# A change to a kernel

A Trainium2 kernel in raw Bass. Each change is traced through the code before it is run; then its result is given, and at the end why.

## The inputs

From the reference program:

~~~python
kernel_name = 'mk_seq_preln_d1_jaxref_r4_aff5db'
_drawn_inputs = setup_inputs
def setup_inputs(seed: int=0):
    np.random.seed(seed)
    _w = jnp.asarray
    def _L0_attn_setup():
        import jax, jax.numpy as jnp
        import numpy as np
        WINDOW = 16
        B, S, E, H = (2, 512, 256, 16)
        HD = E // H
        def _blocked_mask(seq_len: int) -> jnp.ndarray:
            i = jnp.arange(seq_len)[:, None]
            j = jnp.arange(seq_len)[None, :]
            return (j <= i) & (j >= i - WINDOW)
        key = jax.random.key(seed)
        k1, k2, k3, k4, k5, k6 = jax.random.split(key, 6)
        input_embeddings = jax.random.normal(k1, (B, S, E), dtype=jnp.float32)
        token_ids = jax.random.randint(k2, (B, S), 0, 8000, dtype=jnp.int64)
        in_proj_weight = jax.random.normal(k3, (3 * E, E), dtype=jnp.float32) * 0.02
        in_proj_bias = jax.random.normal(k4, (3 * E,), dtype=jnp.float32) * 0.02
        out_proj_weight = jax.random.normal(k5, (E, E), dtype=jnp.float32) * 0.02
        out_proj_bias = jax.random.normal(k6, (E,), dtype=jnp.float32) * 0.02
        return {'input_embeddings': input_embeddings, 'token_ids': token_ids, 'in_proj_weight': in_proj_weight, 'in_proj_bias': in_proj_bias, 'out_proj_weight': out_proj_weight, 'out_proj_bias': out_proj_bias}
    _L0_attn_in = _L0_attn_setup()
    def _L0_ffn_setup():
        import jax, jax.numpy as jnp
        import numpy as np
        D_MODEL = 256
        key = jax.random.key(seed)
        k_x, k_w, k_a1, k_a2 = jax.random.split(key, 4)
        x = jax.random.normal(k_x, (4, 512, D_MODEL), dtype=jnp.float32)
        weight = jax.random.normal(k_w, (D_MODEL, D_MODEL), dtype=jnp.float32) * 0.02
        aux_weight1 = jax.random.normal(k_a1, (D_MODEL, D_MODEL), dtype=jnp.float32) * 0.02
        aux_weight2 = jax.random.normal(k_a2, (D_MODEL, D_MODEL), dtype=jnp.float32) * 0.02
        bias = jnp.zeros((D_MODEL,), dtype=jnp.float32)
        return {'x': x, 'weight': weight, 'aux_weight1': aux_weight1, 'aux_weight2': aux_weight2, 'bias': bias}
    _L0_ffn_in = _L0_ffn_setup()
    _d = {'L0_attn_input_embeddings': _L0_attn_in['input_embeddings'], 'L0_attn_token_ids': _L0_attn_in['token_ids'], 'L0_attn_in_proj_weight': _L0_attn_in['in_proj_weight'], 'L0_attn_in_proj_bias': _L0_attn_in['in_proj_bias'], 'L0_attn_out_proj_weight': _L0_attn_in['out_proj_weight'], 'L0_attn_out_proj_bias': _L0_attn_in['out_proj_bias'], 'L0_ffn_weight': _L0_ffn_in['weight'], 'L0_ffn_aux_weight1': _L0_ffn_in['aux_weight1'], 'L0_ffn_aux_weight2': _L0_ffn_in['aux_weight2'], 'L0_ffn_bias': _L0_ffn_in['bias']}
    _x0 = _d['L0_attn_input_embeddings']
    _d['L0_attn_input_embeddings'] = jax.random.normal(jax.random.fold_in(jax.random.key(seed), 1), (4, 2048, 256), dtype=_x0.dtype)
    del _x0
    return _d
def setup_inputs(seed=0):
    import zlib
    import numpy as np
    out = dict(_drawn_inputs(seed))
    spreads = {'L0_ffn_bias': (0.0, 2.0)}
    factors = {'L0_attn_in_proj_weight': 8.0,
     'L0_attn_in_proj_bias': 8.0,
     'L0_attn_out_proj_weight': 8.0,
     'L0_attn_out_proj_bias': 12.593,
     'L0_ffn_weight': 8.0,
     'L0_ffn_aux_weight1': 8.0,
     'L0_ffn_aux_weight2': 8.0}
    for name, (base, spread) in spreads.items():
        noise = np.random.default_rng([zlib.crc32(name.encode()), seed]).standard_normal(out[name].shape)
        drawn = base * np.exp(spread * noise) if base else spread * noise
        out[name] = jnp.asarray(drawn.astype(out[name].dtype))
    for name, factor in factors.items():
        out[name] = (out[name] * factor).astype(out[name].dtype)
    return out
~~~

## The kernel

This version passes the check below. Parts that the changes do not touch are left out, as marked.

~~~python
from collections import namedtuple
from contextlib import ExitStack
from itertools import count
import concourse.bass as bass
from concourse import mybir
F32 = mybir.dt.float32
BF16 = mybir.dt.bfloat16
F16 = mybir.dt.float16
I32 = mybir.dt.int32
ALU = mybir.AluOpType
ACT = mybir.ActivationFunctionType
AX = mybir.AxisListType
P = 128
BATCH, SEQ, EMB, HEADS = 4, 2048, 256, 16
HD = EMB // HEADS
WINDOW = 16
EPS = 1e-5
CHUNK = 512
CPB = SEQ // CHUNK
NCH = BATCH * CPB
TPC = CHUNK // P
HALVES = EMB // P
KBS = SEQ // P
HG = 4
PAIRS = BATCH * HALVES
# ... lines 26 to 31 left out
FAST_K = (0, 1, 0)
FAST_DOT = len(FAST_Q) * HD
FAST_ROWS = FAST_DOT + 1
HALF_P = P // 2
PASS_HEADS = HEADS // HALVES
QUADS = PASS_HEADS // 2
KEYS = HALF_P
KBLOCKS = SEQ // KEYS
KPC = CHUNK // KEYS
# ... lines 41 to 62 left out
FAST_BAND = KEYS + WINDOW
# ... lines 64 to 71 left out
def bass_preln_layer(nc, x, w_qkv_t, b_qk, b_v, b_v_sides, w_o_t, b_o, w1_t, a1_t, a2, b_f, out):
    q_parts = nc.dram_tensor("q_parts", (PAIRS, 2, P, SEQ), F16, kind="Internal").ap()
    k_parts = nc.dram_tensor("k_parts", (PAIRS, 2, P, SEQ), F16, kind="Internal").ap()
    guard_keys = nc.dram_tensor("guard_keys", (1, HEADS // 2, SEQ), F16, kind="Internal").ap()
    row_inverse = nc.dram_tensor("row_inverse", (HEADS, CHUNK), F32, kind="Internal").ap()
    q_exact = nc.dram_tensor("q_exact", (PAIRS, PARTS, P, SEQ), BF16, kind="Internal").ap()
    k_exact = nc.dram_tensor("k_exact", (PAIRS, PARTS, P, SEQ), BF16, kind="Internal").ap()
    row_guards = nc.dram_tensor("row_guards", (PAIRS, PARTS, HEADS // HALVES, SEQ), BF16, kind="Internal").ap()
    v_ones = nc.dram_tensor("v_ones", (PAIRS, 2, P, KBS, HG * 2 * HD), F32, kind="Internal").ap()
    context = nc.dram_tensor("context", (PAIRS, P, SEQ), F32, kind="Internal").ap()
    with ExitStack() as ctx:
        def sb(name, shape, dt=F32):
            return ctx.enter_context(nc.sbuf_tensor(name, shape, dt))
        def sem(name):
            return ctx.enter_context(nc.semaphore(name))
        keep = {
            "ident": sb("ident", [P, P]),
            "w_qkv": sb("w_qkv", [P, HALVES, 3 * EMB]),
# ... lines 90 to 96 left out
            "half_power": sb("half_power", [HEADS, 1]),
            "eps": sb("eps", [P, TPC]),
            "head_of": sb("head_of", [P, HALVES, 2 * HEADS], BF16),
            "zeros": sb("zeros", [HEADS, CHUNK], F16),
            "worst": sb("worst", [HEADS, 3, BATCH]),
# ... lines 102 to 105 left out
        with ExitStack() as fast:
            def fast_sb(name, shape, dt=F32):
                return fast.enter_context(nc.sbuf_tensor(name, shape, dt))
            lay = {
                "qs": fast_sb("qs", [P, HEADS // 2, CHUNK], F16),
                "ks": fast_sb("ks", [P, HEADS // 2, SEQ], F16),
                "vs": [fast_sb(f"vs{i}", [P, V_SIZE]) for i in range(2)],
                "guard": fast_sb("guard", [HEADS, CHUNK], F16),
                "qs_in": [sem(f"qs_in{hg}") for hg in range(HALVES)],
            }
            first_batch(nc, keep, lay, x, w_qkv_t, b_qk, b_v_sides, q_parts, k_parts, guard_keys)
            stream(nc, keep, lay, x, w_o_t, b_o, b_f, w1_t, a1_t, a2, q_parts, k_parts, row_inverse, out)
        exact(nc, keep, x, b_v, q_exact, k_exact, row_guards, v_ones, context, out)
def load_queries(sp, lay, step, hg, q_parts):
    b, qc = divmod(step, CPB)
    for e in range(2):
        for r in range(len(FAST_Q)):
            rows = slice(e * HALF_P + r * HD, e * HALF_P + (r + 1) * HD)
# ... lines 124 to 132 stand in the diff
                sp.wait_ge(scored, at + n)
            rows = slice(e * HALF_P + r * HD, e * HALF_P + (r + 1) * HD)
            src = k_parts[b * HALVES + hg, FAST_K[r], :, tokens].rearrange("(u e d) t -> e d u t", e=2, d=HD)[e]
            sp.dma_start(lay["ks"][rows, hg * QUADS:(hg + 1) * QUADS, tokens], src).then_inc(lay["qs_in"][hg], 16)
def load_guards(sp, lay, hg, guard):
    for e in range(2):
        row = e * HALF_P + FAST_DOT
        sp.dma_start(lay["qs"][row:row + 1, hg * QUADS:(hg + 1) * QUADS],
                     guard[hg * PASS_HEADS + e:(hg + 1) * PASS_HEADS:2]).then_inc(lay["qs_in"][hg], 16)
def loads_until(step):
    return 16 * (6 * (step + 1) + (6 * CPB + 2) * (step // CPB + 1))
def first_batch(nc, keep, lay, x, w_qkv_t, b_qk, b_v_sides, q_parts, k_parts, guard_keys):
    with ExitStack() as ctx:
        def sb(name, shape, dt=F32):
            return ctx.enter_context(nc.sbuf_tensor(name, shape, dt))
        def bank(name, shape):
            return ctx.enter_context(nc.psum_tensor(name, shape, F32))
        def sem(name):
            return ctx.enter_context(nc.semaphore(name))
        ident, w_qkv, bias_qk, head_of = keep["ident"], keep["w_qkv"], keep["bias_qk"], keep["head_of"]
        vs = lay["vs"][0]
        guard_row = sb("guard_row", [HEADS // 2, SEQ], F16)
        xin = sb("xin", [P, CPB, TPC, EMB])
        stats = sb("stats", [P, TPC, 6])
        mean_var = sb("mean_var", [P, TPC, 2])
# ... lines 158 to 168 stand in the diff
        shift = sb("shift", [HEADS, 1])
        guard = lay["guard"]
        ps_turn = [bank("ps_turn1", [P, CHUNK]), bank("ps_turn0", [P, CHUNK])]
        ps_norm = ps_turn[1]
        ps_qk = bank("ps_qk", [P, 4, CHUNK])
        ps_v = bank("ps_v", [P, KPC, P])
        bias_qk_in = sem("bias_qk_in")
        w_qkv_in = sem("w_qkv_in")
# ... lines 177 to 181 left out
        x_in = [sem(f"x_in{cc}") for cc in range(CPB)]
# ... lines 183 to 186 left out
        xn_done = sem("xn_done")
        turned = sem("turned")
        turn_copied = sem("turn_copied")
        qk_ready = sem("qk_ready")
        qk_copied = sem("qk_copied")
        squared = sem("squared")
# ... lines 193 to 195 left out
        v_ready = sem("v_ready")
        v_copied = sem("v_copied")
        norms_ready = sem("norms_ready")
        norms_copied = sem("norms_copied")
        max_done = sem("max_done")
# ... lines 201 to 204 left out
        guard_done = sem("guard_done")
        parts_out = [sem("parts_out0"), sem("parts_out1")]
        x_tiles = x.rearrange("(c t p) e -> c p t e", t=TPC, p=P)
        block = ctx.enter_context(nc.Block())
        @block.sync
        def _(sp):
            sp.dma_start(xin[:, 0], x_tiles[0]).then_inc(x_in[0], 16)
            sp.dma_start(w_qkv[:], w_qkv_t.rearrange("(h p) n -> p h n", p=P)).then_inc(w_qkv_in, 16)
            sp.dma_start(bias_qk[:], b_qk).then_inc(bias_qk_in, 16)
            for cc in range(1, CPB):
                sp.dma_start(xin[:, cc], x_tiles[cc]).then_inc(x_in[cc], 16)
            for side in range(2):
                sp.dma_start(keep["bias_v"][side * HALF_P:(side + 1) * HALF_P],
                             b_v_sides[side].partition_broadcast(HALF_P)).then_inc(bias_v_in, 16)
            sp.wait_ge(cleared, 1)
            sp.dma_start(guard_keys[0], guard_row[:]).then_inc(guard_row_out, 16)
            sp.wait_ge(guard_row_out, 16)
            for e in range(2):
                row = e * HALF_P + FAST_DOT
# ... lines 224 to 233 stand in the diff
                    dst = (q_parts, k_parts)[j // 2]
                    sp.dma_start(dst[j % 2, :, :, cc * CHUNK:(cc + 1) * CHUNK].rearrange("a p t -> p a t"),
                                 parts[:, cc % 2, j]).then_inc(parts_out[cc % 2], 16)
                if cc:
# ... lines 238 to 247 stand in the diff
            pool.memset(keep["eps"][:], EPS).then_inc(consts, 1)
            pool.memset(ident[:], 0.0).then_inc(consts, 1)
            pool.wait_ge(consts, 3)
            pool.affine_select(out=ident[:], in_=ident[:], compare_op=ALU.not_equal, fill=1.0, base=0,
                               pattern=[[-1, P]], channel_multiplier=1).then_inc(consts, 1)
            def rsqrt(c):
                pool.wait_ge(stats_done, c + 1)
                pool.tensor_tensor(var_eps[:], mean_var[:, :, 1], keep["eps"][:], ALU.add).then_inc(eps_added, 1)
                pool.wait_ge(eps_added, c + 1)
                pool.tensor_tensor(rstd[:], var_eps[:], keep["minus_half"][:], ALU.pow).then_inc(rstd_done, 1)
            def set_ones(buffer, count):
                columns = lay["vs"][buffer][:, 0:KBLOCKS * V_ROW].rearrange("p (n d) -> p n d", d=V_COLS)
                pool.memset(columns[:, :, HD:V_COLS], 1.0).then_inc(cleared, 1)
                pool.memset(lay["vs"][buffer][:, KBLOCKS * V_ROW:], 1.0).then_inc(cleared, 1)
# ... lines 262 to 267 left out
            pool.memset(head_of[:], 1.0).then_inc(consts, 1)
            pool.wait_ge(consts, 5)
            pool.affine_select(out=head_of[:], in_=head_of[:], compare_op=ALU.is_ge, fill=0.0, base=0,
                               pattern=[[P, HALVES], [-HD, 2 * HEADS]], channel_multiplier=1).then_inc(consts, 1)
            pool.wait_ge(consts, 6)
            pool.affine_select(out=head_of[:], in_=head_of[:], compare_op=ALU.is_ge, fill=0.0, base=HD - 1,
                               pattern=[[-P, HALVES], [HD, 2 * HEADS]], channel_multiplier=-1).then_inc(consts, 1)
# ... lines 275 to 284 left out
            for side in range(2):
                half = keep["allowed"][side * HALF_P:(side + 1) * HALF_P]
# ... lines 287 to 292 left out
            pool.wait_ge(max_done, 2)
            pool.tensor_tensor(product[:], qk_max[:, 0:1], qk_max[:, 1:2], ALU.mult).then_inc(product_done, 1)
            pool.wait_ge(product_done, 1)
            pool.tensor_copy(keep["worst"][:, 0:2, 0], qk_max[:]).then_inc(worst_done, 1)
# ... lines 297 to 303 left out
        def _(dve):
            def normalise_a(c):
                dve.wait_ge(x_in[c], 16)
                if c:
                    dve.wait_ge(rstd_done, c)
                for t in range(TPC):
                    dve.bn_stats(stats[:, t], xin[:, c, t]).then_inc(stats_step, 1)
# ... lines 311 to 314 left out
            def normalise_b(c):
# ... lines 316 to 318 left out
                for t in range(TPC):
                    last = dve.tensor_scalar(xn[:, t], xin[:, c, t], mean_var[:, t, 0:1], rstd[:, t:t + 1],
                                             ALU.subtract, ALU.mult)
                last.then_inc(xn_done, 1)
            def split(c, j):
                par = c % 2
                dve.wait_ge(qk_copied, c * 4 + j + 1)
                dve.tensor_scalar(parts[:, par, j, 0], qk_f[:, j], SCALE_UP, None, ALU.mult).then_inc(high_done, 1)
                dve.wait_ge(high_done, c * 4 + j + 1)
                dve.scalar_tensor_tensor(out=parts[:, par, j, 1], in0=qk_f[:, j], scalar=SCALE_UP,
                                         in1=parts[:, par, j, 0], op0=ALU.mult, op1=ALU.subtract).then_inc(low_done, 1)
            def step(c):
                par = c % 2
                dve.wait_ge(parts_out[par], c // 2 * 64)
                more = c < CPB - 1
                if more:
                    normalise_a(c + 1)
# ... lines 336 to 349 stand in the diff
                        vs[:, at:at + 4 * V_ROW].rearrange("p (k n d) -> p k n d", k=4, d=V_COLS)[:, :, :, 0:HD],
                        ps_v[:, k * 4:k * 4 + 4].rearrange("p k (n d) -> p k n d", d=HD),
                        keep["bias_v"][:].rearrange("p (n d) -> p n d", d=HD).unsqueeze(1).to_broadcast(
# ... lines 353 to 373 stand in the diff
            act.activation(bias_qk[:, 0:HALVES], bias_qk[:, 0:HALVES], ACT.Copy, scale=HD ** -0.5).then_inc(q_bias_scaled, 1)
            act.wait_ge(q_bias_scaled, 1)
# ... lines 376 to 382 stand in the diff
                    act.wait_ge(qk_ready, c * 4 + j + 1)
                    if c:
                        act.wait_ge(low_done, c * 4 + j - 3)
                    act.activation(qk_f[:, j], ps_qk[:, j], ACT.Identity, bias=bias_qk[:, j:j + 1],
                                   scale=scale).then_inc(qk_copied, 1)
                    if c:
# ... lines 389 to 399 stand in the diff
                for t in range(TPC):
                    last = pe.transpose(ps_turn[half][:, t * P:(t + 1) * P], xn[:, t, half * P:(half + 1) * P],
                                        ident[:])
                last.then_inc(turned, 1)
            pe.wait_ge(consts, 4)
            pe.wait_ge(xn_done, 1)
            turn(0, 0)
            turn(0, 1)
# ... lines 408 to 455 stand in the diff
    at = kb * KEYS - qc * CHUNK
    lo, hi = max(at, 0), min(at + FAST_BAND, CHUNK)
    return (lo, hi - lo, lo - at) if lo < hi else None
def stream(nc, keep, lay, x, w_o_t, b_o, b_f, w1_t, a1_t, a2, q_parts, k_parts, row_inverse, out):
    with ExitStack() as ctx:
        def sb(name, shape, dt=F32):
            return ctx.enter_context(nc.sbuf_tensor(name, shape, dt))
# ... lines 463 to 466 left out
        ident, w_qkv, bias_qk, head_of = keep["ident"], keep["w_qkv"], keep["bias_qk"], keep["head_of"]
        qs, ks = lay["qs"], lay["ks"]
# ... lines 469 to 476 left out
        xin = sb("s_xin", [P, TPC, EMB])
        xt = sb("s_xt", [P, HALVES, CHUNK])
        qk_f = sb("s_qk_f", [P, 2, CHUNK])
        squares = sb("s_squares", [P, 4, CHUNK], BF16)
# ... lines 481 to 493 left out
        qk_sq = sb("s_qk_sq", [HEADS, 2, CPB])
        qk_max = sb("s_qk_max", [HEADS, 2])
        product = sb("s_product", [HEADS, 1])
        bound = sb("s_bound", [HEADS, 1])
        shift = sb("s_shift", [HEADS, 1])
        guard = lay["guard"]
# ... lines 500 to 502 left out
        over = sb("s_over", [HEADS, 3, BATCH])
        over_any = sb("s_over_any", [HEADS, 1])
# ... lines 505 to 511 left out
        scored = sem("scored")
# ... lines 513 to 524 left out
        x_in = sem("s_x_in")
# ... lines 526 to 528 left out
        xn_done = sem("s_xn_done")
        turned = sem("s_turned")
        turn_copied = sem("s_turn_copied")
        qk_ready = sem("s_qk_ready")
# ... lines 533 to 535 left out
        squared = sem("s_squared")
        v_ready = sem("s_v_ready")
        v_copied = sem("s_v_copied")
        norms_ready = sem("s_norms_ready")
        norms_copied = sem("s_norms_copied")
        max_done = sem("s_max_done")
        worst_done = sem("s_worst_done")
        shift_done = sem("s_shift_done")
        guard_done = sem("s_guard_done")
        ffn_in = sem("ffn_in")
# ... lines 546 to 550 left out
        parts_out = sem("s_parts_out")
# ... lines 552 to 569 left out
        a1t, a2s, w1t, a12 = f_xn[:, 0:2], f_xn[:, 2:4], pre[:, 0:2], pre[:, 2:4]
        x_tiles = x.rearrange("(c t p) e -> c p t e", t=TPC, p=P)
        out_tiles = out.rearrange("(c t p) e -> c p t e", t=TPC, p=P)
        PROJECTED = NCH - CPB
        def unit(u):
            step, r = divmod(u, STEP)
            b, qc = divmod(step, CPB)
            hg, i = divmod(r, KBLOCKS)
# ... lines 578 to 594 left out
        def _(sp):
            def move_sums(step, hg):
# ... lines 597 to 600 left out
                for side in range(2):
                    first = (hg * PASS_HEADS + side * HG) * 8
                    sp.dma_start(sums[first:first + HG * 8], raw[HD:P:32, side]).then_inc(sums_in, 16)
            def move_context(step, hg):
                move_sums(step, hg)
                if step:
                    sp.wait_ge(y_ready, step * 2)
                for side in range(2):
                    for c in range(HG):
                        rows = slice((side * HG + c) * HD, (side * HG + c + 1) * HD)
                        sp.dma_start(ctx_in[rows, hg], raw[32 * c:32 * c + HD, side]).then_inc(ctx_moved, 16)
            def spread_inverse(step, hg):
                n = step * HALVES + hg
                sp.wait_ge(inverted, n + 1)
                heads = row_inverse[hg * PASS_HEADS:(hg + 1) * PASS_HEADS]
                if step:
                    sp.wait_ge(inverse_in, (n - 1) * 16)
                sp.dma_start(heads.rearrange("h (k t) -> (h k) t", t=HALF_P), sums_inv[hg * HALF_P:(hg + 1) * HALF_P]
# ... lines 619 to 622 left out
                sp.dma_start(inverse[:, hg], heads.unsqueeze(1).to_broadcast([PASS_HEADS, HD, CHUNK])
                             ).then_inc(inverse_in, 16)
            def store_part(step, j):
                b, qc = divmod(step + CPB, CPB)
                sp.wait_ge(low_done, step * 4 + j + 1)
                dst = (q_parts, k_parts)[j // 2]
                sp.dma_start(dst[b * HALVES + j % 2, :, :, qc * CHUNK:(qc + 1) * CHUNK].rearrange("a p t -> p a t"),
                             parts[:, j]).then_inc(parts_out, 16)
            def start_chunk(c):
                if c:
                    sp.wait_ge(result_done, c)
                sp.dma_start(x2[:], x_tiles[c]).then_inc(x2_in, 16)
# ... lines 635 to 637 left out
            def run_step(step):
# ... lines 639 to 641 left out
                if step:
                    sp.wait_ge(scored, begun)
                    load_queries(sp, lay, step, 1, q_parts)
# ... lines 645 to 649 left out
                if step + 1 < PROJECTED:
                    sp.wait_ge(turned, step + 1)
                    sp.dma_start(xin[:], x_tiles[CPB + step + 1]).then_inc(x_in, 16)
                if step and qc == 0:
                    load_guards(sp, lay, 1, guard)
                    for cc in range(CPB):
                        load_keys(sp, lay, b, 1, cc, k_parts, scored, begun + 2 * 12 + 6 * cc)
# ... lines 657 to 659 left out
                if step + 1 < NCH and not qc == CPB - 1:
                    sp.wait_ge(scored, begun + STEP)
                    load_queries(sp, lay, step + 1, 0, q_parts)
                move_context(step, 0)
                spread_inverse(step, 0)
                if projects and qc == CPB - 1:
                    for cc in range(CPB - 1):
                        load_keys(sp, lay, b + 1, 0, cc, k_parts, scored, begun + 2 * 37 + 6 * cc)
                if projects:
                    store_part(step, 2)
                    store_part(step, 3)
                if projects and qc == CPB - 1:
                    sp.wait_ge(parts_out, (step + 1) * 64)
                    load_keys(sp, lay, b + 1, 0, CPB - 1, k_parts, scored, begun + 2 * 48)
# ... lines 674 to 687 stand in the diff
            start_chunk(NCH - 1)
            move_sums(NCH - 1, 1)
            spread_inverse(NCH - 1, 1)
            for t in range(TPC):
                sp.wait_ge(result_done, TAIL + t + 1)
                sp.dma_start(out_tiles[NCH - 1][:, t], pre[:, t]).then_inc(stored, 16)
            sp.wait_ge(stored, (NCH - 1) * 16 + TPC * 16)
        @block.gpsimd
        def _(pool):
# ... lines 697 to 707 left out
            def square(step, j):
# ... lines 709 to 711 left out
                pool.tensor_tensor(squares[:, j], qk_f[:, j % 2], qk_f[:, j % 2], ALU.mult).then_inc(squared, 1)
# ... lines 713 to 717 left out
            def guard_of(b):
                pool.wait_ge(max_done, 2 * b + 2)
                pool.tensor_tensor(product[:], qk_max[:, 0:1], qk_max[:, 1:2], ALU.mult).then_inc(pool_step, 1)
                pool.wait_ge(pool_step, next(pool_steps))
                pool.tensor_copy(keep["worst"][:, 0:2, b + 1], qk_max[:]).then_inc(worst_done, 1)
# ... lines 723 to 725 left out
                if b:
                    pool.wait_ge(guard_done, b)
# ... lines 728 to 757 left out
        def _(dve):
            def mask(u):
                _, qc, _, _, kb = unit(u)
# ... lines 761 to 791 left out
            def statistics(step):
                dve.wait_ge(x_in, step * 16 + 16)
                for t in range(TPC):
                    dve.bn_stats(stats[:, t], xin[:, t]).then_inc(stats_step, 1)
# ... lines 796 to 802 left out
            def normalise(step, pair):
# ... lines 804 to 808 left out
                last.then_inc(xn_done, 1)
            def copy_turned(step):
                dve.wait_ge(turned, step + 1)
                if step:
                    dve.wait_ge(v_ready, step * 2)
                for part in range(2):
                    dve.tensor_copy(xt[:].rearrange("p k (t r i) -> p r k t i", r=2, i=HALF_P)[:, part],
                                    spare[part][:].rearrange("p (k t i) -> p k t i", k=HALVES, t=TPC)
                                    ).then_inc(turn_copied, 1)
            def take_qk(step, j):
                n = step * 4 + j
                dve.wait_ge(qk_ready, n + 1)
                if n >= 2:
                    dve.wait_ge(squared, n - 1)
# ... lines 823 to 830 left out
                if step:
                    dve.wait_ge(parts_out, step * 64)
# ... lines 833 to 837 left out
            def take_v(step, half):
                b, qc = divmod(step + CPB, CPB)
                dve.wait_ge(v_ready, step * 2 + half + 1)
                if step >= CPB:
                    dve.wait_ge(summed, (b - 1) * CPB * STEP)
                at = (qc * KPC + half * 4) * V_ROW
                columns = lay["vs"][b % 2][:, at:at + 4 * V_ROW].rearrange(
                    "p (k n d) -> p k n d", k=4, d=V_COLS)[:, :, :, 0:HD]
                dve.tensor_tensor(
                    columns, spare[0][:].rearrange("p (k n d) -> p k n d", k=4, d=HD),
                    keep["bias_v"][:].rearrange("p (n d) -> p n d", d=HD).unsqueeze(1).to_broadcast(
                        [P, 4, HALVES * HG, HD]), ALU.add).then_inc(dve_step, 1)
                dve.wait_ge(dve_step, next(dve_steps))
                dve.tensor_tensor(columns, columns, spare[1][:].rearrange("p (k n d) -> p k n d", k=4, d=HD),
                                  ALU.add).then_inc(v_copied, 1)
            def take_norms(step):
                b, qc = divmod(step, CPB)
                both = qk_f[0:HALF_P, 0]
                dve.wait_ge(norms_ready, step + 1)
                if b and qc == 0:
                    dve.wait_ge(max_done, 2 * b)
                dve.tensor_copy(both, spare[0][0:HALF_P]).then_inc(dve_step, 1)
                dve.wait_ge(dve_step, next(dve_steps))
                dve.tensor_tensor(both, both, spare[1][0:HALF_P], ALU.add).then_inc(dve_step, 1)
                dve.wait_ge(dve_step, next(dve_steps))
                for w in range(2):
                    dve.tensor_reduce(qk_sq[:, w, qc:qc + 1], qk_f[32 * w:32 * w + HEADS, 0], AX.X,
                                      ALU.max).then_inc(norms_copied, 1)
            def take_maxima(b):
                dve.wait_ge(norms_copied, 2 * CPB * (b + 1))
                if b:
                    dve.wait_ge(worst_done, 2 * b)
                for w in range(2):
                    dve.tensor_reduce(qk_max[:, w:w + 1], qk_sq[:, w], AX.X, ALU.max).then_inc(max_done, 1)
            def write_guard(b):
                dve.wait_ge(shift_done, b + 1)
                for hg in range(HALVES):
                    dve.wait_ge(lay["qs_in"][hg], loads_until(b * CPB))
                dve.tensor_scalar(guard[:], keep["zeros"][:], shift[:], None, ALU.add).then_inc(guard_done, 1)
# ... lines 877 to 1003 left out
            dve.tensor_reduce(fine[:], sums_fine[:], AX.X, ALU.min).then_inc(fine_ready, 1)
# ... lines 1005 to 1010 left out
            dve.tensor_reduce(over_any[:], over[:], AX.XY, ALU.max).then_inc(over_step, 1)
            dve.wait_ge(fine_ready, 2)
            dve.wait_ge(over_step, 3)
            dve.tensor_tensor(bad[0:HEADS], bad[0:HEADS], over_any[:], ALU.max).then_inc(fine_ready, 1)
# ... lines 1015 to 1059 left out
        def _(act):
# ... lines 1061 to 1063 left out
            for u in range(NCH * STEP):
                step, r = divmod(u, STEP)
                for slot in range(2):
                    act.wait_ge(scored, 2 * u + slot + 1)
# ... lines 1068 to 1099 left out
        def _(pe):
            def score(u, slot):
                _, qc, hg, i, kb = unit(u)
                if slot == 0 and i == 0:
                    pe.wait_ge(lay["qs_in"][hg], loads_until(u // STEP))
# ... lines 1105 to 1115 left out
                last.then_inc(scored, 1)
            def weigh(u):
                b, qc, hg, i, kb = unit(u)
                if i == 0:
                    if u:
                        pe.wait_ge(out_free, u // KBLOCKS)
                    if b and qc == 0 and hg == 0:
                        pe.wait_ge(v_copied, b * CPB * 2)
# ... lines 1124 to 1134 left out
            def fold_ffn(stage):
                if stage == 0:
                    pe.wait_ge(ffn_in, 3 * 16)
# ... lines 1138 to 1164 left out
            def turn(step, i):
                if i == 0:
                    pe.wait_ge(xn_done, step * 2 + 2)
                    if step == 1:
                        pe.wait_ge(v_copied, 2)
                    if step > 1:
                        pe.wait_ge(pre_done, step * 2 - 2)
                last = turned_tiles(xin, i // 2, i % 2)
                if i == 3:
                    last.then_inc(turned, 1)
            def project_qk(step, j, i):
                n, k = divmod(i, HALVES)
                if i == 0:
                    if j == 0:
                        pe.wait_ge(turn_copied, step * 2 + 2)
                    elif j == 2 and step:
                        pe.wait_ge(x2_done, step * 2)
                    elif j == 2:
                        pe.wait_ge(ffn_copied, 1)
                    else:
                        pe.wait_ge(qk_copied, step * 4 + j)
                last = product(n * EMB, lambda rows, c: w_qkv[rows, k, j * P + 32 * c:j * P + 32 * c + 32],
                               xt[:, k, n * EMB:(n + 1) * EMB], k)
                if i == 3:
                    last.then_inc(qk_ready, 1)
            def project_v(step, half, i):
                if i == 0:
                    if half == 0:
                        pe.wait_ge(qk_copied, step * 4 + 4)
                    else:
                        pe.wait_ge(norms_copied, step * 2 + 2)
                kb = half * 4 + i
                for k in range(HALVES):
                    for c in range(4):
                        side, part_keys = divmod(c, 2)
                        keys = slice(kb * KEYS + part_keys * 32, kb * KEYS + part_keys * 32 + 32)
                        for part in range(2):
                            rows = slice(part * HALF_P, part * HALF_P + HALF_P)
                            last = pe.matmul(spare[part][32 * c:32 * c + 32, i * P:(i + 1) * P], xt[rows, k, keys],
                                             w_qkv[rows, k, 2 * EMB + side * P:2 * EMB + (side + 1) * P],
                                             start=(k == 0), stop=(k == HALVES - 1))
                if i == 3:
                    last.then_inc(v_ready, 1)
            def sum_squares(step):
                pe.wait_ge(squared, step * 4 + 4)
                pe.wait_ge(v_copied, step * 2 + 1)
                for k in range(HALVES):
                    for w in range(2):
                        for part in range(2):
                            rows = slice(part * HALF_P, part * HALF_P + HALF_P)
                            last = pe.matmul(spare[part][32 * w:32 * w + 32], head_of[rows, k], squares[rows, 2 * w + k],
                                             start=(k == 0), stop=(k == HALVES - 1))
                last.then_inc(norms_ready, 1)
# ... lines 1218 to 1335 left out
def exact_project(nc, sems, passed, banks, keep, x, b_v, q_exact, k_exact, v_ones):
    with ExitStack() as ctx:
        def sb(name, shape, dt=F32):
            return ctx.enter_context(nc.sbuf_tensor(name, shape, dt))
        def sem(name):
            return sems.enter_context(nc.semaphore(name))
        ident, w_qkv, bias_qk = keep["ident"], keep["w_qkv"], keep["bias_qk"]
        bias_v = sb("e_bias_v", [P, EMB])
        xin = sb("e_xin", [P, TPC, EMB])
# ... lines 1345 to 1349 left out
        xt = sb("e_xt", [P, HALVES, CHUNK])
# ... lines 1351 to 1354 left out
        ps_turn, ps_qk = banks[:, 0:2], banks[:, 2:6]
        ps_v = banks[:, 6:8].rearrange("p a (t e) -> p (a t) e", e=EMB)
        bias_in = sem("e_bias_in")
        x_in = sem("e_x_in")
# ... lines 1359 to 1363 left out
        xn_done = sem("e_xn_done")
        turned = sem("e_turned")
        turn_copied = sem("e_turn_copied")
        qk_ready = sem("e_qk_ready")
        qk_copied = sem("e_qk_copied")
        v_ready = sem("e_v_ready")
        v_copied = sem("e_v_copied")
# ... lines 1371 to 1375 left out
        x_tiles = x.rearrange("(c t p) e -> c p t e", t=TPC, p=P)
        def project_sync(sp):
            sp.sem_inc(stored, BEGUN)
            sp.dma_start(bias_v[:], b_v.partition_broadcast(P)).then_inc(bias_in, 16)
            with sp.Fori(0, BATCH) as b:
                for cc in range(CPB):
# ... lines 1382 to 1385 left out
                    for j in range(4):
                        sp.wait_ge(split_done, c * 4 + j + 1)
                        carry(sp, passed)
                        dst = (q_exact, k_exact)[j // 2]
# ... lines 1390 to 1473 left out
def exact_attend(nc, sems, passed, banks, keep, q_exact, k_exact, row_guards, v_ones, context):
    with ExitStack() as ctx:
        def sb(name, shape, dt=F32):
            return ctx.enter_context(nc.sbuf_tensor(name, shape, dt))
# ... lines 1478 to 1505 left out
        scored = sem("g_scored")
# ... lines 1507 to 1534 left out
        def attend_sync(sp):
            def body(n, par, g):
# ... lines 1537 to 1549 left out
                dst = row_guards[bass.ds(n, 1), :, par * HG:(par + 1) * HG].rearrange(
# ... lines 1551 to 1567 left out
        def attend_tensor(pe):
            def body(n, par, g):
# ... lines 1570 to 1585 left out
                for u in range(UNITS):
                    qc, kb = divmod(u, KBS)
# ... lines 1588 to 1653 left out
def exact_finish(nc, sems, passed, banks, keep, x, context, out):
    with ExitStack() as ctx:
        def sb(name, shape, dt=F32):
            return ctx.enter_context(nc.sbuf_tensor(name, shape, dt))
# ... lines 1658 to 1661 left out
        xin = sb("f_xin", [P, CPB, TPC, EMB])
# ... lines 1663 to 1668 left out
        xt = sb("f_xt", [P, HALVES, CHUNK])
# ... lines 1670 to 1673 left out
        ps_turn = banks[:, 4:6]
# ... lines 1675 to 1683 left out
        xn_done = sem("f_xn_done")
        turned = sem("f_turned")
        turn_copied = sem("f_turn_copied")
# ... lines 1687 to 1691 left out
        x_tiles = x.rearrange("(c t p) e -> c p t e", t=TPC, p=P)
# ... lines 1693 to 1711 left out
            def step(c, b, cc):
                nxt = ahead(b, cc, CPB)
                if nxt:
                    sp.wait_ge(y_ready, c * TPC + TPC)
                    carry(sp, passed)
                    sp.wait_ge(biased, c + 1)
                    carry(sp, passed)
                    load(*nxt)
                sp.wait_ge(result_done, c + 1)
                carry(sp, passed)
                sp.dma_start(out_tiles[bass.ds(c, 1)].rearrange("o p t e -> (o p) t e"),
                             result[:, cc % 2]).then_inc(stored[cc % 2], 16)
# ... lines 1724 to 1738 left out
            def step(c, b, cc):
                if ahead(b, cc, 3):
                    pool.wait_ge(result_done, c)
                    add_bias(*ahead(b, cc, 3))
                if ahead(b, cc, 2):
                    rsqrt(*ahead(b, cc, 2))
# ... lines 1745 to 1772 left out
            def step(c, b, cc):
                if ahead(b, cc, 1):
                    normalise(*ahead(b, cc, 1))
                if ahead(b, cc, 2):
                    add_attention(*ahead(b, cc, 2))
                dve.wait_ge(squash_done, c)
                for t in range(TPC):
                    dve.wait_ge(f_ready, c * TPC + 2 * (t // 2) + 2)
                    dve.tensor_tensor(pre[:, t], ps_f[:, t], keep["bias_f"][:], ALU.add).then_inc(pre_done, 1)
                dve.wait_ge(squash_done, c + 1)
                dve.wait_ge(stored[cc % 2], b * 32 + cc // 2 * 16)
                dve.tensor_tensor(result[:, cc % 2], x2[:, cc], squashed[:], ALU.add).then_inc(result_done, 1)
# ... lines 1785 to 1789 left out
            def step(c, b, cc):
                for half in range(HALVES):
                    act.wait_ge(turned, c * 2 + half + 1)
                    act.wait_ge(f_ready, c * TPC)
                    act.activation(xt[:, half], ps_turn[:, half], ACT.Copy).then_inc(turn_copied, 1)
                act.wait_ge(pre_done, c * TPC + TPC)
                act.wait_ge(result_done, c)
                act.activation(squashed[:], pre[:], ACT.Tanh).then_inc(squash_done, 1)
# ... lines 1798 to 1808 left out
            def step(c, b, cc):
                pe.wait_ge(xn_done, c + 1)
                pe.wait_ge(turn_copied, c * 2)
                carry(pe, passed)
                for half in range(HALVES):
                    for t in range(TPC):
                        last = pe.transpose(ps_turn[:, half, t * P:(t + 1) * P], xn[:, t, half * P:(half + 1) * P],
                                            ident[:])
                    last.then_inc(turned, 1)
                if ahead(b, cc, 2):
                    project_out(*ahead(b, cc, 2))
                pe.wait_ge(turn_copied, c * 2 + 2)
                pe.wait_ge(pre_done, c * TPC)
                for t in range(TPC):
                    for k in range(HALVES):
                        last = pe.matmul(ps_f[:, t], xt[:, k, t * P:(t + 1) * P], keep["w_ffn"][:, k],
                                         start=(k == 0), stop=(k == HALVES - 1))
                    last.then_inc(f_ready, 1)
# ... lines 1827 to 1830 left out
def exact(nc, keep, x, b_v, q_exact, k_exact, row_guards, v_ones, context, out):
    with ExitStack() as ctx:
        met = ctx.enter_context(nc.semaphore("met"))
        passed = ctx.enter_context(nc.semaphore("passed"))
        banks = ctx.enter_context(nc.psum_tensor("e_banks", [P, 8, CHUNK], F32))
# ... lines 1836 to 1920 left out
~~~

## The check

Each version is built for the chip and then run in the instruction-level simulator with its race detector on. The run must end, and the outputs must be finite and agree with the reference within bounds. A version can fail by a data race, a semaphore race, a deadlock, NaN or inf, wrong values, a read of memory that it has not written, or a refusal by the build. The simulator fills memory that was never written with NaN and refuses most reads of bytes that still belong to an earlier tile.

## Change 1, to the kernel above

~~~diff
--- before.py
+++ after.py
@@ -124,9 +124,9 @@
             src = q_parts[b * HALVES + hg, FAST_Q[r], :, qc * CHUNK:(qc + 1) * CHUNK].rearrange(
                 "(u e d) t -> e d u t", e=2, d=HD)[e]
             sp.dma_start(lay["qs"][rows, hg * QUADS:(hg + 1) * QUADS], src).then_inc(lay["qs_in"][hg], 16)
-def load_keys(sp, lay, b, hg, cc, k_parts, scored=None, at=0):
+def load_keys(sp, lay, b, hg, cc, k_parts, scored=None, at=0, parities=(0, 1)):
     tokens = slice(cc * CHUNK, (cc + 1) * CHUNK)
-    for e in range(2):
+    for e in parities:
         for r in range(len(FAST_K)):
             n = e * len(FAST_K) + r
             if scored is not None and n % 2 == 0:
@@ -158,11 +158,11 @@
         var_eps = sb("var_eps", [P, TPC])
         rstd = sb("rstd", [P, TPC])
         xn = sb("xn", [P, TPC, EMB])
-        xt = sb("xt", [P, 2, HALVES, CHUNK])
+        xt = sb("xt", [P, CPB, HALVES, CHUNK])
         qk_f = sb("qk_f", [P, 4, CHUNK])
         squares = sb("squares", [P, 4, CHUNK], BF16)
         parts = sb("parts", [P, 2, 4, 2, CHUNK], F16)
-        qk_sq = sb("qk_sq", [HEADS, 2, CPB])
+        qk_sq = sb("qk_sq", [HALF_P, CPB])
         qk_max = sb("qk_max", [HEADS, 2])
         product = sb("product", [HEADS, 1])
         bound = sb("bound", [HEADS, 1])
@@ -224,10 +224,10 @@
                 sp.dma_start(lay["ks"][row:row + 1], guard_keys).then_inc(guard_keys_in, 16)
             def load_chunk(cc):
                 sp.wait_ge(parts_out[cc % 2], (cc // 2 + 1) * 64)
-                for hg in range(HALVES):
-                    if cc == 0:
+                if cc == 0:
+                    for hg in range(HALVES):
                         load_queries(sp, lay, 0, hg, q_parts)
-                    load_keys(sp, lay, 0, hg, cc, k_parts)
+                load_keys(sp, lay, 0, 0, cc, k_parts)
             for cc in range(CPB):
                 for j in range(4):
                     sp.wait_ge(low_done, cc * 4 + j + 1)
@@ -238,10 +238,8 @@
                     load_chunk(cc - 1)
             for par in range(2):
                 sp.wait_ge(parts_out[par], CPB // 2 * 64)
-            load_keys(sp, lay, 0, 0, CPB - 1, k_parts)
+            load_keys(sp, lay, 0, 0, CPB - 1, k_parts, parities=(0,))
             sp.wait_ge(guard_keys_in, 2 * 16)
-            sp.wait_ge(guard_done, 1)
-            load_guards(sp, lay, 0, guard)
         @block.gpsimd
         def _(pool):
             pool.memset(keep["minus_half"][:], -0.5).then_inc(consts, 1)
@@ -336,14 +334,16 @@
                 split(c, 0)
                 if more:
                     normalise_b(c + 1)
-                for j in range(1, 4):
+                split(c, 1)
+                if c:
+                    take_norms(c - 1)
+                for j in range(2, 4):
                     split(c, j)
+            def take_v(c):
                 if c == 0:
                     dve.wait_ge(cleared, 3)
                     dve.wait_ge(bias_v_in, 2 * 16)
                 for k in range(KPC // 4):
-                    if k:
-                        take_norms(c)
                     dve.wait_ge(v_ready, c * 2 + k + 1)
                     at = (c * KPC + k * 4) * V_ROW
                     dve.tensor_tensor(
@@ -353,21 +353,24 @@
                             [P, 4, HALVES * HG, HD]), ALU.add).then_inc(v_copied, 1)
             def take_norms(c):
                 dve.wait_ge(norms_ready, c + 1)
-                for w in range(2):
-                    dve.tensor_reduce(qk_sq[:, w, c:c + 1], ps_norm[32 * w:32 * w + HEADS], AX.X,
-                                      ALU.max).then_inc(norms_copied, 1)
+                dve.tensor_reduce(qk_sq[:, c:c + 1], ps_norm[0:HALF_P], AX.X, ALU.max).then_inc(norms_copied, 1)
                 if c == CPB - 1:
-                    dve.wait_ge(norms_copied, 2 * CPB)
+                    dve.wait_ge(norms_copied, CPB)
                     for w in range(2):
-                        dve.tensor_reduce(qk_max[:, w:w + 1], qk_sq[:, w], AX.X, ALU.max).then_inc(max_done, 1)
+                        dve.tensor_reduce(qk_max[:, w:w + 1], qk_sq[32 * w:32 * w + HEADS], AX.X, ALU.max
+                                          ).then_inc(max_done, 1)
             normalise_a(0)
             dve.wait_ge(consts, 2)
             normalise_b(0)
             for c in range(CPB):
                 step(c)
+            take_norms(CPB - 1)
+            take_v(0)
             dve.wait_ge(cleared, 7)
             dve.wait_ge(shift_done, 1)
             dve.tensor_scalar(guard[:], keep["zeros"][:], shift[:], None, ALU.add).then_inc(guard_done, 1)
+            for c in range(1, CPB):
+                take_v(c)
         @block.scalar
         def _(act):
             act.wait_ge(bias_qk_in, 16)
@@ -376,7 +379,7 @@
             def copy_turned(c):
                 for half in range(HALVES):
                     act.wait_ge(turned, c * 2 + half + 1)
-                    act.activation(xt[:, c % 2, half], ps_turn[half][:], ACT.Identity).then_inc(turn_copied, 1)
+                    act.activation(xt[:, c, half], ps_turn[half][:], ACT.Identity).then_inc(turn_copied, 1)
             def step(c):
                 for j in range(4):
                     scale = HD ** -0.5 if j < HALVES else 1.0
@@ -389,11 +392,16 @@
                         act.wait_ge(norms_ready, c)
                     act.activation(squares[:, j], ps_qk[:, j], ACT.Square, bias=bias_qk[:, j:j + 1],
                                    scale=scale).then_inc(squared, 1)
-                if c < CPB - 1:
-                    copy_turned(c + 1)
+                    if j == 2 and c < CPB - 1:
+                        copy_turned(c + 1)
             copy_turned(0)
             for c in range(CPB):
                 step(c)
+            for par in range(2):
+                act.wait_ge(parts_out[par], CPB // 2 * 64)
+            load_keys(act, lay, 0, 0, CPB - 1, k_parts, parities=(1,))
+            act.wait_ge(guard_done, 1)
+            load_guards(act, lay, 0, guard)
         @block.tensor
         def _(pe):
             def turn(c, half):
@@ -408,48 +416,54 @@
             pe.wait_ge(w_qkv_in, 16)
             def sum_squares(c):
                 pe.wait_ge(squared, c * 4 + 4)
-                if c < CPB - 1:
-                    pe.wait_ge(turn_copied, c * 2 + 4)
+                pe.wait_ge(turn_copied, min(c * 2 + 4, CPB * 2))
                 if c == 0:
                     pe.wait_ge(consts, 7)
+                else:
+                    pe.wait_ge(norms_copied, c)
                 for j in range(4):
                     at = 32 * (j // 2)
-                    last = pe.matmul(ps_norm[at:at + HEADS], head_of[:, j % 2, 0:HEADS], squares[:, j],
+                    last = pe.matmul(ps_norm[at:at + 2 * HEADS], head_of[:, j % 2], squares[:, j],
                                      start=(j % 2 == 0), stop=(j % 2 == 1))
                 last.then_inc(norms_ready, 1)
-            def step(c):
-                par = c % 2
-                more = c < CPB - 1
-                pe.wait_ge(turn_copied, c * 2 + 2)
-                for j in range(4):
-                    if c:
-                        pe.wait_ge(squared, c * 4 + j - 3)
-                    for k in range(HALVES):
-                        last = pe.matmul(ps_qk[:, j], w_qkv[:, k, j * P:(j + 1) * P], xt[:, par, k],
-                                         start=(k == 0), stop=(k == HALVES - 1))
-                    last.then_inc(qk_ready, 1)
-                if more:
-                    pe.wait_ge(xn_done, c + 2)
-                    turn(c + 1, 0)
+            def project_qk(c, j):
                 if c:
-                    pe.wait_ge(norms_copied, c * 2)
-                if more:
-                    turn(c + 1, 1)
-                for kb in range(KPC):
-                    if kb == KPC // 2:
-                        sum_squares(c)
+                    pe.wait_ge(squared, c * 4 + j - 3)
+                for k in range(HALVES):
+                    last = pe.matmul(ps_qk[:, j], w_qkv[:, k, j * P:(j + 1) * P], xt[:, c, k],
+                                     start=(k == 0), stop=(k == HALVES - 1))
+                last.then_inc(qk_ready, 1)
+            def project_v(c, half):
+                for kb in range(half * 4, half * 4 + 4):
                     if c and kb % 4 == 0:
-                        pe.wait_ge(v_copied, c * 2 - 1 + kb // 4)
+                        pe.wait_ge(v_copied, c * 2 - 1 + half)
                     for k in range(HALVES):
                         for side in range(2):
                             last = pe.matmul(ps_v[side * HALF_P:(side + 1) * HALF_P, kb],
-                                             xt[:, par, k, kb * KEYS:(kb + 1) * KEYS],
+                                             xt[:, c, k, kb * KEYS:(kb + 1) * KEYS],
                                              w_qkv[:, k, 2 * EMB + side * P:2 * EMB + (side + 1) * P],
                                              start=(k == 0), stop=(k == HALVES - 1))
-                    if kb % 4 == 3:
-                        last.then_inc(v_ready, 1)
+                last.then_inc(v_ready, 1)
             for c in range(CPB):
-                step(c)
+                pe.wait_ge(turn_copied, c * 2 + 2)
+                project_qk(c, 0)
+                project_qk(c, 1)
+                if c:
+                    sum_squares(c - 1)
+                project_qk(c, 2)
+                if c < CPB - 1:
+                    pe.wait_ge(xn_done, c + 2)
+                    turn(c + 1, 0)
+                    if c:
+                        pe.wait_ge(norms_copied, c)
+                    turn(c + 1, 1)
+                project_qk(c, 3)
+            project_v(0, 0)
+            sum_squares(CPB - 1)
+            project_v(0, 1)
+            for c in range(1, CPB):
+                for half in range(2):
+                    project_v(c, half)
 def key_order(qc):
     return [(KPC * qc + 2 * KPC + i) % KBLOCKS for i in range(KBLOCKS)]
 def masked_columns(qc, kb):
@@ -674,14 +688,15 @@
                     load_queries(sp, lay, step + 1, 0, q_parts)
                     sp.wait_ge(guard_done, b + 1)
                     load_guards(sp, lay, 0, guard)
-            load_keys(sp, lay, 0, 1, CPB - 1, k_parts)
+            sp.dma_start(xin[:], x_tiles[CPB]).then_inc(x_in, 16)
             load_guards(sp, lay, 1, guard)
-            sp.dma_start(xin[:], x_tiles[CPB]).then_inc(x_in, 16)
+            for cc in range(CPB):
+                load_keys(sp, lay, 0, 1, cc, k_parts, scored, 2 * (2 + 3 * cc))
+            for dst, src in ((a1t, a1_t), (a2s, a2), (w1t, w1_t)):
+                sp.dma_start(dst, src.rearrange("(h p) n -> p h n", p=P)).then_inc(ffn_in, 16)
             sp.dma_start(keep["w_o"][:], w_o_t.rearrange("(h p) n -> p h n", p=P)).then_inc(rest_in, 16)
             for dst, src in ((keep["bias_o"], b_o), (keep["bias_f"], b_f)):
                 sp.dma_start(dst[:], src.partition_broadcast(P)).then_inc(rest_in, 16)
-            for dst, src in ((a1t, a1_t), (a2s, a2), (w1t, w1_t)):
-                sp.dma_start(dst, src.rearrange("(h p) n -> p h n", p=P)).then_inc(ffn_in, 16)
             for step in range(NCH):
                 run_step(step)
             store_result(NCH - 2)
~~~

### Trace

1. Hunks in order.
- `load_keys` gains `parities=(0, 1)`; the e-loop runs over it.
- `xt` becomes [P, CPB, HALVES, CHUNK]; `qk_sq` becomes [64, CPB].
- `load_chunk` loads only hg 0 keys; queries of both hg still load at cc 0.
- sp tail: chunk 3 keys for e=0 only; the `guard_done` wait and `load_guards` leave sp.
- DVE: `take_norms(c-1)` moves into step c after `split(c, 1)`; `take_v` moves past all steps, with the guard write between `take_v(0)` and `take_v(1)`.
- `take_norms`: one reduce over `ps_norm[0:64]`, one `norms_copied` per chunk; maxima from `qk_sq[32*w:32*w+HEADS]`.
- act: `copy_turned(c+1)` after j == 2 into `xt[:, c+1]`; act issues the e=1 keys and hg 0 guards.
- pe: `sum_squares` writes 32 rows per w; order is now qk 0, qk 1, sums of c-1, qk 2, turns, qk 3; all v last.
- stream sp: `xin` load first, guards, hg 1 keys with `scored` waits, then `ffn_in`, then `rest_in`.

2. Load counts. `loads_until(0)` = 16*(6+26) = 512, so 32 DMAs per hg. For hg 0: queries 6, chunks 0 to 2 give 18, chunk 3 gives 3 on sp and 3 on act, guards 2; total 32. For hg 1: queries 6, guards 2, keys 24; total 32. Two queues now increment `qs_in[0]`, but the score's wait needs all 512, so no partial mix satisfies it. Step 1's hg 0 queries wait for `scored` at `begun + STEP`, after step 0's wait has passed. The counts agree.

3. Act's key loads. Does act read `k_parts` before it is stored? Each parity of `parts_out` receives 2 chunks * 4 DMAs * 16 = 128, and act waits `CPB // 2 * 64` = 128 on both. The Trainium skill's DMA page says the full increment means all data has landed, and that queue order does not suffice; the wait is on the full count. Rows for e=0 and e=1 are disjoint. The guard read follows `act.wait_ge(guard_done, 1)`.

4. PE, act and DVE, first trip (c=0). PE waits `turn_copied` 2, issues qk 0 to 2, waits `xn_done` 2, issues turn(1, 0) and turn(1, 1), then qk 3. DVE runs `normalise_a(1)`, `split(0, 0)`, `normalise_b(1)`; the latter gives `xn_done` 2 once pool's rsqrt has run, and split(0, 0) needs only qk 0. Act does j=0 to 2, then waits `turned` 3 and 4, copies, then j=3. Nothing waits backwards.

5. Middle trip (c=1). PE: qk 0 needs `squared` 2, qk 1 needs 3. `sum_squares(0)` needs `squared` 4, `turn_copied` 4, `consts` 7; act supplied the copies after j=2 of step 0. Act j=0 writes `qk_f`, then waits `norms_ready` 1 before overwriting `squares[:, 0]`. DVE `split(1, 1)` needs `qk_copied` 6, which act's j=1 gives after `norms_ready` 1. `take_norms(0)` gives `norms_copied` 1, which releases turn(2, 1). Act's copy after j=2 waits for that turn. The chain is qk 1, sums, norms, turn, copy; it has no cycle.

6. Last trip (c=3). No turn follows. `sum_squares(2)` waits `turn_copied` 8 and `norms_copied` 2. After the loop come project_v(0, 0), `sum_squares(3)` (`squared` 16, `turn_copied` min(10, 8) = 8, `norms_copied` 3), then project_v(0, 1). DVE runs `take_norms(3)`, then `take_v(0)`. The min avoids an unreachable 10.

7. Does the bank shared by `ps_norm` and `ps_turn[1]` collide? The sums of c-1 overwrite turn(c, 1) only after `turn_copied` 2c+2. The next turn into it waits `norms_copied` c, after DVE's read. The next sums also wait `norms_copied`. PE, act and DVE never meet in that bank unordered.

8. Rows of `ps_norm[0:64]`: are 16 to 31 and 48 to 63 written? `head_of[:, j % 2]` has 2*HEADS = 32 columns, so the matmuls write 0 to 31 and 32 to 63. The affine selects leave 1 only where 0 <= 128h + p - 16n <= 15, so columns n >= 16 are zero: finite values. Each w group owns its own quadrant, so each `start` clears only its own bits, as the Trainium skill's PSUM page describes. M=32 at partition 32 is a legal column tile.

9. `qk_sq` slices start at partitions 0 and 32, while `qk_max` starts at 0. One SBUF input per reduce, so the two-input quadrant hazard does not apply. The reads follow `norms_copied` 4, the count of four single increments, so the same-engine read-after-write is fenced.

10. V path. `ps_v` is 8*128*4 = 4096 bytes, one bank per half. project_v(1, 0) waits `v_copied` 1 and (1, 1) waits 2; project_v(3, 1) waits 6. `take_v(c)` waits `v_ready` 2c+k+1. The guard write between needs `shift_done`, which follows `max_done` 2 from `take_norms(3)`, already issued. PE merely pauses. `xt` holds all four chunks, so late v reads see intact data and `copy_turned` overwrites nothing.

11. Space. `xt` grows from 8192 to 16384 bytes per partition. The total needs V_SIZE and omitted allocations, so no exact sum is possible. The visible large first-batch buffers (`xin` 16384, `xt` 16384, `parts` 16384, `qk_f` 8192, and 4096 each for `xn`, `squares`, `guard_row`) come to about 68 KiB; `qs` and `ks` add 40 KiB. That shows no overflow. PSUM is unchanged at 2+4+2 = 8 banks.

12. Block boundary. sp no longer waits `guard_done`, yet stream reads `guard`. Act waits on it before its own last DMAs, and the DVE write precedes the remaining take_v work; the close of the block stands between. Batch 0's last `vs` writes have no printed wait in `weigh` (`if b and ...`), before or after the change, so the boundary must carry them; its code is not printed. Later, `write_guard(0)` waits both `qs_in` at 512, so hg 1's guard read finishes before the overwrite.

13. Stream prologue waits. At cc=0, `at` = 4 gives waits 4, 6, 8; at cc=3, `at` = 22 gives 22, 24, 26. Step 0 scores hg 0 for units 0 to 31, up to `scored` 64, from loads already issued. hg 1 keys are first needed at unit 32, so those waits alone do not loop. The destination is hg 1's part of `ks`, which hg 0's scores do not touch. PE alone increments `scored`.

14. Can PE stop before `scored` 26? `fold_ffn` stage 0 waits `ffn_in` 48, now issued after the wait for 26. If the fold came before unit 13's scores, sp and PE would wait on each other. `project_qk(0, 2)` waits `ffn_copied` 1, so the fold stands before j=2; turn and j=0, j=1 each have four pieces (i 0 to 3), which suggests about 12 units ahead of it if pieces are one per unit. The schedule is in the omitted lines 1218 to 1335. The margin is thin but not shown to be broken. `xin` for the turn is issued before these waits, so turn itself is not starved. `weigh` waits `out_free` at i == 0 for u > 0, first at unit 32.

15. Weighing. First-batch ordering, counts, rows and banks close on printed lines. The riskiest new access is the sums in the shared bank, closed by `pe.wait_ge(turn_copied, min(c * 2 + 4, CPB * 2))` and the `norms_copied` wait before turn(c+1, 1). The open risk is deadlock through `ffn_in` behind `scored` 26; space is a smaller one. No printed line shows a failure, so the forecast is a pass.

Verdict before the run: it passes the check (chance of passing: 74 in 100).

### Result

The version passed the check. It also gave the right result on a Trainium2 chip.

## Why change 1 passed

A near version failed with a data race:

~~~text
PsumBankConflict: PSUM bank conflict (core 0): PE WRITE(ps_turn0) and the earlier DVE READ(ps_turn0) both use PSUM bank 1, partitions 0-31, and nothing orders them: the earlier instruction is DVE instruction #79 and engine PE is only synchronized with DVE instructions through #74.
Prior Instruction I-345 : DVE TensorReduce wait:S[norms_ready]>=3 out=[dt.float32@qk_sq_set+2:[[4, 64], [1, 1]]] in=[dt.float32@ps_turn0_set:[[512, 64], [1, 512]]] op=AluOpType.max axis=AxisListType.X  update:S[norms_copied]++1
[cut]
~~~

From that version to this one:

~~~diff
--- before.py
+++ after.py
@@ -420,4 +420,6 @@
                 if c == 0:
                     pe.wait_ge(consts, 7)
+                else:
+                    pe.wait_ge(norms_copied, c)
                 for j in range(4):
                     at = 32 * (j // 2)
~~~

The easiest break was the last norms sum. `ps_norm = ps_turn[1]` is the tensor named `ps_turn0`, so transposes, norm sums and the DVE reduce share one bank.

For earlier chunks, turn(c+1, 1) already waits `norms_copied` c, which puts DVE's read of sums c-1 before any later PE write. After the last trip there is no turn: `if c < CPB - 1` skips it at c=3. `sum_squares(3)` then follows `sum_squares(2)` with no transpose between them. Its `squared` 16 wait brings in act, which waited `norms_ready` 3 and `low_done` 12 (split(2, 3), earlier on DVE than take_norms(2)), never DVE's read; `turn_copied` 8 is older still. Only `pe.wait_ge(norms_copied, c)`, 3 at c=3, keeps the overwrite behind take_norms(2).

The near version lacks exactly that `else` branch. Its message names the DVE TensorReduce that waits `norms_ready` 3, which is take_norms(2), reading `ps_turn0`. The PE write is not identified by instruction; it is likely the first matmul of `sum_squares(3)`, which writes partitions 0-31.

The rule comes from the message and the Trainium skill's PSUM page: two engines touching one bank and quadrant must be ordered. The simulator flagged the near version; its chip run is not run.

The trace in hindsight. Step 7 decided it with "The next sums also wait `norms_copied`", and step 6 gave the value 3.

Step 5, "qk 0 needs `squared` 2, qk 1 needs 3": `c * 4 + j - 3` at c=1 gives 1 and 2.

Step 14, "before unit 13's scores": counting from 0, `scored` 26 is complete after unit 12.

Step 15, "closed by `pe.wait_ge(turn_copied, min(c * 2 + 4, CPB * 2))` and the `norms_copied` wait before turn(c+1, 1)": neither protects `sum_squares(3)`; the wait inside `sum_squares` does.

Steps 11, 12 and 14 rested on left-out lines, and step 14's 12 units was a guess. The pass settles space, the block boundary and the `ffn_in` deadlock doubt for the simulator; the chip run also gave the right result.

To carry over. When a reordering delays a PSUM reader, check the last trip separately: a wait that rides on the next iteration's transpose disappears there, so the next writer of that bank needs its own wait on the reader.
